# A change to a kernel

A Trainium2 kernel in raw Bass. Each change is traced through the code before it is run; then its result is given, and at the end why.

## The inputs

From the reference program:

~~~python
kernel_name = 'mk_recurrent_d1_jaxref_r4_57ef6a'
~~~

The reference program's inputs, by name, type and shape:

~~~text
L0_attn_x: float32 [4, 1024, 256]
L0_attn_Wq: float32 [256, 1024]
L0_attn_bq: float32 [1024]
L0_attn_Wkv: float32 [256, 256]
L0_attn_bkv: float32 [256]
L0_attn_Wo: float32 [1024, 256]
L0_ffn_router_w: float32 [256, 8]
L0_ffn_router_b: float32 [8]
L0_ffn_w1: float32 [8, 256, 1024]
L0_ffn_b1: float32 [8, 1024]
L0_ffn_w2: float32 [8, 1024, 256]
L0_ffn_b2: float32 [8, 256]
~~~

## The kernel

This version passes the check below. Parts that the changes do not touch are left out, as marked.

~~~python
from contextlib import ExitStack
import numpy as np
import concourse.bass as bass
from concourse import mybir
F32, F16, BF16, I32, U32 = (mybir.dt.float32, mybir.dt.float16, mybir.dt.bfloat16, mybir.dt.int32,
                            mybir.dt.uint32)
ALU, ACT, AX = mybir.AluOpType, mybir.ActivationFunctionType, mybir.AxisListType
ds = bass.ds
P = 128
WS = 64.0
EPS = 1e-5
MASKED = -3.0e38
FAR = -3.0e38
HEADS, HD = 8, 128
# ... lines 15 to 50 left out
def build(nc, x, wq, bq, wkv, bkv, wo, rw, rb, w1, b1, w2, b2, cst, pe, out):
    NB_, T, D = x.shape
    N = NB_ * T
    NT = N // P
    E, _, H = w1.shape
    DC, HT = D // P, H // P
# ... lines 57 to 59 left out
    UNITS = 2 * N // P + E - 1
    NBLK = UNITS - TWIN
    C_TH, C_BL = C_E + E, C_E + E + 2 * MOST
    C_FU = C_BL + UNITS
    C_LN, C_TK = C_FU + NBLK, C_FU + NBLK + P
    C_TRI = C_TK + NT
    TRI = (NT + 1) * E
    CW = C_TRI + NT * E // P * TRI
    SC = float(HD) ** -0.25
    SLOTS = UNITS * P
    W1, W2 = DC * H, HT * D
    WE = 2 * W1 + 2 * W2
    B_Q, B_K = E * HT, E * HT + HEADS
    PIECES = 8
# ... lines 74 to 77 left out
    xp_d = nc.dram_tensor("xn_split", (N, 2 * D), F16, kind="Internal").ap()
    xp_v = xp_d.rearrange("(n p) d -> p n d", p=P)
    rows_d = nc.dram_tensor("expert_rows", (SLOTS, 2 * D), F16, kind="Internal").ap()
    y_d = nc.dram_tensor("expert_outputs", (SLOTS, D), F32, kind="Internal").ap()
    y_v = y_d.rearrange("(k p) d -> p k d", p=P)
    xT_d = nc.dram_tensor("xn_turned", (NB_ - 1, P, QT * 2 * DC * P), F16, kind="Internal").ap()
    wo_d = nc.dram_tensor("wo_split", (P, 2, HEADS, D), F16, kind="Internal").ap()
    def tensors(ctx):
        def pb(name, shape, dt):
            return ctx.enter_context(nc.psum_tensor(name, shape, dt))
        def sem(name):
            return ctx.enter_context(nc.semaphore(name))
        return pb, sem
# ... lines 91 to 95 left out
    bias = kept.take("bias", [P, E * HT + HEADS + 2], F32)
    id16 = kept.take("id16", [P, P], F16)
# ... lines 98 to 100 left out
    wkv_p = kept.take("wkv_p", [P, 2, DC, 2 * HD], F16)
# ... lines 102 to 104 left out
    rowx = [moe.take(f"rowx{i}", [P, 2 * D], F16) for i in range(4)]
    bxT = [moe.take(f"bxT{i}", [P, 2, 2 * DC, P], F16) for i in range(3)]
    table_at = moe.at - 2 * 2 * 2 * DC * P * 2
    w_at = moe.at
    w_p = moe.take("w_p", [P, E * WE], F16)
    y = [moe.take(f"y{i}", [P, 2, D], F32) for i in range(3)]
    wo_b = moe.take("wo_b", [P, 2, 2, D], F16)
# ... lines 112 to 117 left out
    x_all = raw.take("a_x_all", [P, NT, D], F32)
# ... lines 119 to 122 left out
    xTb_next = top.take("xTb_next", [P, QT, 2 * DC, P], F16)
    wq_late = top.take("wq_late", [P, 2 * DC * HEADS * HD], F16)
# ... lines 125 to 136 left out
    ld = [whole.enter_context(nc.semaphore(f"rows_in{i}")) for i in range(3)]
    eu_ = whole.enter_context(nc.semaphore("e_up"))
# ... lines 139 to 162 left out
    def load(eng, n):
        if n >= 3:
            eng.wait_ge(eu_, 4 * (n - 3) + 4)
        for t, m in enumerate(places_of(n)):
# ... lines 167 to 170 left out
    def stage(eng, p):
# ... lines 172 to 178 left out
        elif p >= WO:
            eng.dma_start(pair, wo[(p - WO) * 2 * P:(p - WO + 1) * 2 * P, :].rearrange("(g p) d -> p g d", p=P)).then_inc(wl[p % 2], 16)
        elif p >= WQ:
            eng.dma_start(flat, wq[c * P:(c + 1) * P, g * 512:(g + 1) * 512]).then_inc(wl[p % 2], 16)
        elif part < 4:
# ... lines 184 to 186 left out
    def halves(p):
# ... lines 188 to 192 left out
        if p >= WQ:
            at = part // 2 * HEADS * HD + part % 2 * 512
            low = DC * HEADS * HD
            return wq_late[:, at:at + 512], wq_late[:, low + at:low + at + 512], 0
# ... lines 197 to 202 left out
    def split(eng, p):
# ... lines 204 to 210 left out
        eng.tensor_scalar(full, full, WS, 1.0, ALU.mult, ALU.mult).then_inc(ws_, 1)
# ... lines 212 to 214 left out
        eng.tensor_tensor(lo, full, hi, ALU.subtract).then_inc(wd_, 1)
# ... lines 216 to 218 left out
    def first_low(eng, q):
        hi, lo, _ = halves(q)
        eng.wait_ge(wh0_, q + 1)
        eng.scalar_tensor_tensor(lo, raw_of(q), WS, hi, ALU.mult, ALU.subtract).then_inc(wd_, 1)
# ... lines 223 to 231 left out
GROUP_OF = {u: (i, sum(w + 1 for w in g[:g.index(u)]) * P) for i, g in enumerate(GROUPS) for u in g}
TURNED_ORDER = (1, 3, 0, 2, 4)
GROUP_AT = {i: sum(2 * (u + 1) for g in TURNED_ORDER[:x] for u in GROUPS[g]) for x, i in enumerate(TURNED_ORDER)}
# ... lines 235 to 237 left out
class Jobs:
    def __init__(self, heads):
        self.at, self.order, self.bank = {}, [], []
        for k in range(5 * heads):
            n, i = k // 5, k % 5
            b = n // HEADS
            job, bank = None, "J"
            if n == 0:
                job, bank = (("V", 0, 0), ("V", 0, 1), ("Q", 2, 0), ("Q", 2, 1), None)[i], ("J", "O0", "O1", "J", "")[i]
            elif i in (0, 2) and n + 2 < heads:
                job = ("Q", n + 2, i // 2)
            elif i == 1 and n % HEADS >= 4 and HEADS * (b + 1) < heads:
                job, bank = ("KKVV"[n % HEADS - 4], b + 1, n % 2), "S"
            if job:
                self.at[k] = len(self.order)
                self.order.append(job)
                self.bank.append(bank)
    def issued(self, k):
        return sum(1 for s in self.at if s < k)
    def turned(self, q):
        return sum(1 for p in range(q + 1) if self.order[p][0] != "V")
    def freed(self, q):
        return max((p + 1 for p in range(q) if self.bank[p] == self.bank[q]), default=0)
    def count(self, kind, m):
        return self.order.index((kind, m, 1)) + 1
def routing(v, ctx, sem, psU):
    T, QT, D, DC, E, NT, NBLK, UNITS, MOST, TWIN = (v[k] for k in ("T", "QT", "D", "DC", "E", "NT", "NBLK", "UNITS", "MOST", "TWIN"))
    SC, HT, PIECES, CW, C_TH, C_BL, C_FU, C_LN, C_TK, C_TRI, TRI = (v[k] for k in ("SC", "HT", "PIECES", "CW", "C_TH", "C_BL", "C_FU", "C_LN", "C_TK", "C_TRI", "TRI"))
    pos, who, gate, blk_e, bias, id16, idb, maskb, pe_sb = (v[k] for k in (
        "pos", "who", "gate", "blk_e", "bias", "id16", "idb", "maskb", "pe_sb"))
    xf, xp_v, xT_d, xTb_next, xs_, wh0_, halves = (v[k] for k in ("xf", "xp_v", "xT_d", "xTb_next", "xs_", "wh0_", "halves"))
# ... lines 269 to 275 stand in the diff
    w_raw = v["w_raw"]
    def sb(name, shape, dt):
        return area.take("a_" + name, shape, dt)
    c_sb = sb("tables", [P, CW], F32)
    x_all = v["x_all"]
    xp = sb("xp", [P, NT, 2, D], F16)
    xT = sb("xT", [P, NT - QT, 2 * DC, P], F16)
    dead = Arena(v["nc"], v["x_at"])
    oh_r = dead.take("a_oh_r", [P, CHUNKS, P, PER], F16)
    assert dead.at <= v["x_at"] + NT * D * 2
    oh_q = sb("oh_q", [P, CHUNKS, UNITS, PER], F16)
    L, L2, slot = (sb(s, [P, NT, E], F32) for s in ("L", "L2", "slot"))
    both, oh = (sb(s, [P, 2, NT, E], F32) for s in ("both", "oh"))
    cand, oh0, oh1 = both[:, 0], oh[:, 0], oh[:, 1]
    tri16 = sb("tri16", [P, PARTS, TRI], F16)
    tot16 = sb("tot16", [P, PARTS * P], F16)
    over = Arena(v["nc"], v["table_at"])
    lane16 = over.take("a_lane16", [P, P, PER], F16)
    unit16 = over.take("a_unit16", [P, UNITS, PER], F16)
    assert over.at <= v["w_at"]
    ids16 = sb("ids16", [P, NT], F16)
    r16 = sb("r16", [P, COLS], F16)
    q16 = sb("q16", [P, COLS], F16)
    up16 = sb("up16", [P, P], F16)
    one16 = sb("one16", [P, P], F16)
    brow = sb("brow", [ROWS, P], F32)
    rbb = sb("rbb", [P, E], F32)
    eps = sb("eps", [P, 1], F32)
    rw_s = sb("rw_s", [P, DC, E], F32)
    rw_p = sb("rw_p", [P, 2, DC, E], F16)
    st = sb("st", [P, NT, 6], F32)
    mv = sb("mv", [P, NT, 2], F32)
    rs = sb("rs", [P, 4, NT], F32)
    M16 = sb("M16", [P, NT * E], F16)
    m_ = [sb(f"m{i}", [P, NT], F32) for i in range(2)]
    at_ = sb("at", [P, 2, NT], F32)
    ix = [at_[:, i] for i in range(2)]
    ex = sb("ex", [P, 3, NT], F32)
    se = [sb(f"scane{i}", [P, 2, E], F32) for i in range(2)]
    nbl = sb("nbl", [P, 2, E], F32)
    q_i = sb("q_i", [P, 2, NT], U32)
    cmpb = sb("cmpb", [P, max(NBLK, 2 * MOST) * E], F32)
    bf = sb("bf", [P, 2, NBLK], F32)
    ends, lim, move, last = (sb(s, [P, E], F32) for s in ("ends", "lim", "move", "last"))
    first = sb("first", [P, 1], F32)
    assert area.at <= v["top_at"]
    lanes, units, ids = c_sb[:, C_LN:C_LN + P], c_sb[:, C_BL:C_BL + UNITS], c_sb[:, C_TK:C_TK + NT]
    flat = [psU[i][:, :, :].rearrange("p a n -> p (a n)") for i in range(6)]
    turn_bank, psX, psJ = flat[:4], flat[4], flat[5]
    psL = psX[:, 0:NT * E]
# ... lines 326 to 331 stand in the diff
    (s_b, s_bz, s_rh, s_rl, s_lg, s_ch, s_pos, s_diff, s_pick, s_tot, s_t16, s_cnt, s_e, s_oh, s_sp) = map(sem, (
        "bias_turned", "bias_kept", "rw_hi", "rw_lo", "logits", "chain", "slots_known",
        "top_diff", "picked", "totals", "totals_kept", "counted", "exp_diff", "one_hot", "slots_placed"))
    def before(p, some):
        return sum(1 for i in range(p + 1) if i in some)
# ... lines 337 to 354 stand in the diff
                        at = (4 * t + 2 * h + c) * P
                        mm = eng.transpose(bank[:, at:at + P], xp[:, 2 * p + t, h, c * P:(c + 1) * P], id16[:, :])
# ... lines 357 to 364 stand in the diff
                    for c in range(DC):
                        mm = eng.matmul(psL[:, t * E:(t + 1) * E], turned(p)[:, i, 2 * a + c, :], rw_p[:, b, c, :],
                                        start=(k == 0), stop=(k == 3 * DC - 1))
                        k += 1
            if p == TWOS - 1:
                mm.then_inc(s_lg, 1)
        def counts():
            eng.wait_ge(s_one, 1)
            eng.wait_ge(s_pick, 1)
            for h in range(PARTS):
                mm = eng.matmul(psJ[:, h * P:(h + 1) * P], M16[:, h * P:(h + 1) * P], one16[:, :], start=True, stop=True)
            mm.then_inc(s_tot, 1)
            eng.wait_ge(s_tab, 4)
            eng.wait_ge(s_t16, 1)
            for h in range(PARTS):
                eng.matmul(psR, tot16[:, h * P:(h + 1) * P], tri16[:, h, :], start=(h == 0), stop=False)
            eng.matmul(psR[:, 0:NT * E], up16[:, :], M16[:, :], start=False, stop=True).then_inc(s_cnt, 1)
        def place(s):
            eng.wait_ge(s_oh, s + 1)
            for j in range(PER):
                mm = eng.matmul(psJ[:, 0:UNITS], oh_r[:, s, :, j], oh_q[:, s, :, j],
                                start=(s == 0 and j == 0), stop=(s == CHUNKS - 1 and j == PER - 1))
# ... lines 387 to 399 stand in the diff
        counts()
        for s in range(CHUNKS):
# ... lines 402 to 413 stand in the diff
        eng.dma_start(c_sb[:, 0:C_TRI], cst[:, 0:C_TRI]).then_inc(s_c, 16)
        for dst, src in ((rw_s[:, :, :], rw.rearrange("(c p) e -> p c e", p=P)),
                         (rbb[:, :], rb.partition_broadcast(P)),
                         (brow[0:E * HT, :], b1.rearrange("e (h p) -> (e h) p", p=P)),
                         (brow[E * HT:E * HT + HEADS, :], bq.rearrange("(h p) -> h p", p=P)),
                         (brow[E * HT + HEADS:, :], bkv.rearrange("(h p) -> h p", p=P))):
            eng.dma_start(dst, src).then_inc(s_br, 16)
        eng.dma_start(c_sb[:, C_TRI:], cst[:, C_TRI:]).then_inc(s_ct, 16)
        eng.wait_ge(s_z, 1)
        eng.activation(ex[:, 2, 0:1], eps[:, :], ACT.Sqrt)
        eng.wait_ge(s_c, 16)
        for dst, src in ((id16[:, :], c_sb[:, 0:P]), (idb[:, :], c_sb[:, 0:P]), (maskb[:, :], c_sb[:, P:2 * P]),
                         (up16[:, :], c_sb[:, 2 * P:3 * P])):
# ... lines 427 to 449 stand in the diff
                         (unit16[:, :, :], units.unsqueeze(2).to_broadcast([P, UNITS, PER])), (ids16[:, :], ids)):
            eng.activation(dst, src, ACT.Copy).then_inc(s_tab, 1)
        for q in range(PIECES):
            weights(q)
        eng.wait_ge(s_diff, 1)
        eng.activation(ex[:, 0, :], ex[:, 2, :], ACT.Exp).then_inc(s_e, 1)
        for q in range(PIECES, 2 * PIECES):
            weights(q)
        eng.dma_start(pe_sb[:, :], pe).then_inc(s_pe, 16)
        eng.wait_ge(s_pe, 16)
    def on_vector(eng):
        n_ch = [0]
        def step(ins):
            n_ch[0] += 1
            ins.then_inc(s_ch, 1)
        def link(ins):
            step(ins)
            eng.wait_ge(s_ch, n_ch[0])
        def stats(g):
            eng.wait_ge(s_x[g], 16)
            for n in range(4 * g, 4 * g + 4):
                eng.bn_stats(st[:, n, :], x_all[:, n, :]).then_inc(s_bn, 1)
        def variance(n1, sl):
            eng.wait_ge(s_bn, n1)
            step(eng.tensor_tensor(mv[:, sl, 0], st[:, sl, 1], st[:, sl, 4], ALU.add))
            step(eng.tensor_tensor(rs[:, 1, sl], st[:, sl, 1], st[:, sl, 4], ALU.subtract))
            link(eng.tensor_tensor(rs[:, 2, sl], st[:, sl, 2], st[:, sl, 5], ALU.add))
            step(eng.tensor_scalar(mv[:, sl, 0], mv[:, sl, 0], 0.5, None, ALU.mult))
            link(eng.tensor_tensor(rs[:, 1, sl], rs[:, 1, sl], rs[:, 1, sl], ALU.mult))
            link(eng.tensor_scalar(rs[:, 1, sl], rs[:, 1, sl], 0.25, None, ALU.mult))
            eng.scalar_tensor_tensor(mv[:, sl, 1], rs[:, 2, sl], 1.0 / D, rs[:, 1, sl], ALU.mult, ALU.add).then_inc(s_var, 1)
        def rstd(k, sl):
            eng.wait_ge(s_sd, k)
            step(eng.tensor_scalar(rs[:, 1, sl], mv[:, sl, 1], EPS, None, ALU.add))
            link(eng.reciprocal(rs[:, 2, sl], rs[:, 0, sl]))
            link(eng.tensor_tensor(rs[:, 3, sl], rs[:, 2, sl], rs[:, 2, sl], ALU.mult))
            link(eng.tensor_tensor(rs[:, 3, sl], rs[:, 3, sl], rs[:, 1, sl], ALU.mult))
            link(eng.tensor_scalar(rs[:, 3, sl], rs[:, 3, sl], -0.5, 1.5, ALU.mult, ALU.add))
            eng.tensor_tensor(rs[:, 0, sl], rs[:, 2, sl], rs[:, 3, sl], ALU.mult).then_inc(s_rs, 1)
            eng.wait_ge(s_rs, k)
        def normal(p):
            for t in (2 * p, 2 * p + 1):
                a = eng.tensor_scalar(x_all[:, t, :], x_all[:, t, :], mv[:, t, 0:1], rs[:, 0, t:t + 1], ALU.subtract, ALU.mult)
            a.then_inc(s_xn, 1)
        def low(p):
            sl = slice(2 * p, 2 * p + 2)
            eng.wait_ge(s_xh, p + 1)
# ... lines 497 to 508 stand in the diff
        cnt = psR[:, NT * E:(NT + 1) * E]
        def choose(i):
            src, hot = ((L, oh0), (L2, oh1))[i]
            if i == 0:
                eng.wait_ge(s_lg, 1)
                link(eng.scalar_tensor_tensor(L[:, :, :], psL.rearrange("p (n e) -> p n e", e=E), 1.0 / WS,
                                              rbb[:, :].unsqueeze(1).to_broadcast([P, NT, E]), ALU.mult, ALU.add))
            link(eng.tensor_reduce(m_[i][:, :], src[:, :, :], AX.X, ALU.max))
            link(eng.tensor_tensor(cand[:, :, :], src[:, :, :], wide_e(m_[i][:, :]), ALU.is_lt))
            link(eng.scalar_tensor_tensor(cand[:, :, :], cand[:, :, :], float(E), numbers, ALU.mult, ALU.add))
            link(eng.tensor_reduce(ix[i][:, :], cand[:, :, :], AX.X, ALU.min))
            link(eng.tensor_tensor(hot[:, :, :], numbers, wide_e(ix[i][:, :]), ALU.is_equal))
            if i == 0:
                link(eng.scalar_tensor_tensor(L2[:, :, :], oh0[:, :, :], FAR, L[:, :, :], ALU.mult, ALU.add))
            else:
                eng.tensor_tensor(M16[:, :].rearrange("p (n e) -> p n e", e=E), oh0[:, :, :], oh1[:, :, :],
                                  ALU.add).then_inc(s_pick, 1)
                eng.tensor_tensor(ex[:, 2, :], m_[1][:, :], m_[0][:, :], ALU.subtract).then_inc(s_diff, 1)
        def gates():
            eng.wait_ge(s_e, 1)
            link(eng.tensor_scalar(ex[:, 1, :], ex[:, 0, :], 1.0, None, ALU.add))
            link(eng.reciprocal(gate[:, 0, :], ex[:, 1, :]))
            step(eng.tensor_tensor(gate[:, 1, :], ex[:, 0, :], gate[:, 0, :], ALU.mult))
        def blocks():
            cm = cmpb[:, 0:2 * MOST * E].rearrange("p (j e k) -> p j e k", j=2, e=E)
            eng.wait_ge(s_cnt, 1)
            for j in range(2):
                link(eng.tensor_tensor(cm[:, j], c_sb[:, C_TH + j * MOST:C_TH + (j + 1) * MOST].unsqueeze(1).to_broadcast([P, E, MOST]),
                                       cnt.unsqueeze(2).to_broadcast([P, E, MOST]), ALU.is_lt))
            link(eng.tensor_reduce(nbl[:, :, :], cm, AX.X, ALU.add))
            link(eng.tensor_tensor(nbl[:, 0, :], nbl[:, 0, :], nbl[:, 1, :], ALU.subtract))
# ... lines 540 to 543 left out
            step(eng.tensor_scalar(first[:, :], se[1][:, 1, E - 1:E], 2.0, 2.0 * TWIN, ALU.mult, ALU.max))
            step(eng.tensor_scalar(ends[:, :], se[1][:, 1, :], 2.0, None, ALU.mult))
            step(eng.tensor_scalar(lim[:, :], nbl[:, 1, :], float(BLK), None, ALU.mult))
            link(eng.tensor_tensor(se[0][:, :, :], se[1][:, :, :], nbl[:, :, :], ALU.subtract))
            link(eng.scalar_tensor_tensor(move[:, :], se[0][:, 0, :], first[:, :], ends[:, :], ALU.add, ALU.subtract))
        def ranks():
# ... lines 550 to 552 left out
            step(eng.scalar_tensor_tensor(slot[:, :, :], row(se[0][:, 1, :]), float(BLK), rank, ALU.mult, ALU.add))
            link(eng.tensor_tensor(cand[:, :, :], rank, row(lim[:, :]), ALU.is_ge))
            link(eng.tensor_tensor(cand[:, :, :], cand[:, :, :], row(move[:, :]), ALU.mult))
            link(eng.scalar_tensor_tensor(slot[:, :, :], cand[:, :, :], float(P), slot[:, :, :], ALU.mult, ALU.add))
        def slots():
            link(eng.tensor_tensor(both[:, :, :, :], oh[:, :, :, :], slot[:, :, :].unsqueeze(1).to_broadcast([P, 2, NT, E]), ALU.mult))
            link(eng.tensor_reduce(at_[:, :, :], both[:, :, :, :], AX.X, ALU.add))
            link(eng.tensor_copy(pos[:, :, :], at_[:, :, :]))
            link(eng.tensor_scalar(q_i[:, :, :], pos[:, :, :], 7, None, ALU.logical_shift_right))
            link(eng.tensor_copy(q16[:, :], q_i[:, :, :].rearrange("p i n -> p (i n)")))
            eng.scalar_tensor_tensor(r16[:, :], q16[:, :], -float(P), at_[:, :, :].rearrange("p i n -> p (i n)"),
                                     ALU.mult, ALU.add).then_inc(s_pos, 1)
            eng.wait_ge(s_pos, 1)
        def owners():
            cb = cmpb[:, 0:NBLK * E].rearrange("p (k e) -> p k e", e=E)
            ones = NBLK - TWIN
            step(eng.tensor_scalar(last[:, :], se[1][:, 0, :], first[:, :], None, ALU.add))
            link(eng.tensor_tensor(cb, c_sb[:, C_FU:C_FU + NBLK].unsqueeze(2).to_broadcast([P, NBLK, E]),
                                   ends[:, :].unsqueeze(1).to_broadcast([P, NBLK, E]), ALU.is_ge))
            link(eng.tensor_reduce(bf[:, 0, :], cb, AX.X, ALU.add))
            link(eng.tensor_tensor(cb[:, 0:ones], c_sb[:, C_FU + TWIN:C_FU + NBLK].unsqueeze(2).to_broadcast([P, ones, E]),
                                   last[:, :].unsqueeze(1).to_broadcast([P, ones, E]), ALU.is_ge))
            step(eng.tensor_reduce(bf[:, 1, TWIN:], cb[:, 0:ones], AX.X, ALU.add))
            link(eng.scalar_tensor_tensor(bf[:, 0, :], bf[:, 0, :], float(E), bf[:, 0, :], ALU.is_lt, ALU.mult))
            link(eng.tensor_tensor(bf[:, 0, TWIN:], bf[:, 0, TWIN:], bf[:, 1, TWIN:], ALU.add))
            eng.tensor_scalar(blk_e[:, :], bf[:, 0, :], float(E - 1), None, ALU.min).then_inc(v["own_"], 1)
        def one_hots(s):
            at = slice(s * PER, (s + 1) * PER)
            step(eng.tensor_tensor(oh_r[:, s], lane16[:, :, :], r16[:, at].unsqueeze(1).to_broadcast([P, P, PER]), ALU.is_equal))
            link(eng.tensor_tensor(oh_q[:, s], unit16[:, :, :], q16[:, at].unsqueeze(1).to_broadcast([P, UNITS, PER]),
                                   ALU.is_equal))
            c = s * PER % NT
            eng.tensor_tensor(oh_q[:, s], oh_q[:, s], ids16[:, c:c + PER].unsqueeze(1).to_broadcast([P, UNITS, PER]),
                              ALU.mult).then_inc(s_oh, 1)
        for g in range(4):
            stats(g)
# ... lines 589 to 613 stand in the diff
        eng.tensor_copy(tot16[:, :], psJ[:, 0:PARTS * P]).then_inc(s_t16, 1)
        gates()
        blocks()
        ranks()
        slots()
        eng.wait_ge(s_tab, 4)
        for s in range(CHUNKS):
            one_hots(s)
        eng.wait_ge(s_sp, 1)
        eng.tensor_scalar(who[:, :], psJ[:, 0:UNITS], float(T * 2), None, ALU.add).then_inc(v["who_"], 1)
        owners()
        for q in range(PIECES):
            v["first_low"](eng, q)
# ... lines 627 to 632 stand in the diff
            v["gather"](eng, n)
    def on_sync(eng):
        for g in range(LOADS):
            eng.dma_start(x_all[:, 4 * g:4 * g + 4, :], xf[:, 4 * g:4 * g + 4, :]).then_inc(s_x[g], 16)
        eng.wait_ge(s_x[5], 16)
# ... lines 638 to 643 stand in the diff
        low_done(eng, TWOS - 1)
        eng.dma_start(w_raw[1][:, 0:4, :].rearrange("p (c g) n -> p c (g n)", c=DC), w1[1].rearrange("(c p) n -> p c n", p=P)).then_inc(s_w[2], 16)
        eng.dma_start(w_raw[1][:, 4:8, :].rearrange("p q (g d) -> p (q g) d", d=D), w2[1].rearrange("(g p) d -> p g d", p=P)).then_inc(s_w[3], 16)
# ... lines 647 to 652 stand in the diff
            eng.dma_start(xT_d[b], xT[:, b * QT:(b + 1) * QT].rearrange("p t h n -> p (t h n)")).then_inc(v["xk_"], 16)
        for n in range(2):
            v["straight"](eng, n)
    return on_tensor, on_scalar, on_vector, on_gpsimd, on_sync
def experts(v, ctx, sem, psU, psY):
    D, DC, E, HT, H, W1, W2, WE, NBLK, UNITS = (v[k] for k in ("D", "DC", "E", "HT", "H", "W1", "W2", "WE", "NBLK", "UNITS"))
    blk_e, bias, w_p, bxT, b2, y_v, ld, up_ = (v[k] for k in ("blk_e", "bias", "w_p", "bxT", "b2", "y_v", "ld", "eu_"))
    st_, TWIN = v["st_"], v["TWIN"]
    units_of, loaded = v["units_of"], v["loaded"]
    FIRST = v["FIRST"]
    wd_, PIECES, AHEAD, QT, y_o, y = (v[k] for k in ("wd_", "PIECES", "AHEAD", "QT", "y_o", "y"))
    R, U, PAIR = 2 * P, 6, HT // 2
    area = Arena(v["nc"], v["moe_at"])
    sb = area.take
    b2b = sb("b2b", [P, E * D], F32)
    h32 = [sb(f"h32_{i}", [P, 2, R], F32) for i in range(4)]
    hp = [sb(f"hp{i}", [P, 2, HT, R], F16) for i in range(2)]
    assert area.at <= v["top_at"]
    b_l = sem("b2_in")
    (rl_, hh_, hl_, dn_, yb_) = map(sem, ("e_relu", "e_hi", "e_lo", "e_down", "e_rows"))
    def expert(eng, n):
        b = v["ORDER"][n]
        return eng.value_load(blk_e[0:1, b:b + 1], min_val=0, max_val=E - 1)
    def on_sync(eng):
        for n in range(2, 4):
            v["straight"](eng, n)
        for n in range(4, AHEAD):
            v["keep"](eng, n)
# ... lines 681 to 693 left out
    def on_tensor(eng):
# ... lines 695 to 706 left out
        def down(n, t, g, k):
            a, b = PASSES[k]
            mm = eng.matmul(psY[n % 2][:, t, :], hp[n % 2][:, a, g, t * P:(t + 1) * P],
                            weight(n, 2 * W1 + (2 * g + b) * D, D),
                            start=(g == 0 and k == 0), stop=(g == HT - 1 and k == 2))
            if t == len(units_of(n)) - 1 and g == HT - 1 and k == 2:
# ... lines 713 to 720 left out
        for n in range(NBLK + 1):
# ... lines 722 to 733 left out
            for g in range(HT):
# ... lines 735 to 742 left out
                for k in range(3 * DC):
# ... lines 744 to 747 left out
                    elif n and k % 2:
# ... lines 749 to 752 left out
    def on_scalar(eng):
# ... lines 754 to 758 left out
        for n in range(NBLK):
            e = expert(eng, n)
            rows = len(units_of(n)) * P
            for q in range(PAIR):
# ... lines 763 to 766 left out
                for g in range(2):
                    a = eng.activation(h32[w % 4][:, g, 0:rows], psU[w % U][:, g, 0:rows], ACT.Relu,
                                       bias=bias[:, ds(e * HT + 2 * q + g, 1)], scale=1.0 / WS)
# ... lines 770 to 778 left out
    def on_vector(eng):
        def split(n, q):
# ... lines 781 to 784 left out
            sl, rows = slice(2 * q, 2 * q + 2), slice(0, len(units_of(n)) * P)
            full, hi, lo = h32[w % 4][:, :, rows], hp[n % 2][:, 0, sl, rows], hp[n % 2][:, 1, sl, rows]
            eng.tensor_copy(hi, full).then_inc(hh_, 1)
            eng.wait_ge(hh_, w + 1)
            eng.tensor_tensor(lo, full, hi, ALU.subtract).then_inc(hl_, 1)
        def rows(n):
# ... lines 791 to 797 left out
            eng.scalar_tensor_tensor(y[n % 3][:, 0:tiles, :], psY[n % 2][:, 0:tiles, :], 1.0 / WS,
                                     b2b[:, ds(e * D, D)].unsqueeze(1).to_broadcast([P, tiles, D]),
                                     ALU.mult, ALU.add).then_inc(yb_, 1)
# ... lines 801 to 822 left out
def front(nc, v):
    with ExitStack() as ctx:
        def sem(name):
            return ctx.enter_context(nc.semaphore(name))
        psU = [ctx.enter_context(nc.psum_tensor(f"psU{i}", [P, 2, 2 * P], F32)) for i in range(6)]
        psY = [ctx.enter_context(nc.psum_tensor(f"psY{i}", [P, 2, 2 * P], F32)) for i in range(2)]
        route, expert = routing(v, ctx, sem, psU), experts(v, ctx, sem, psU, psY)
# ... lines 830 to 850 left out
def attention(nc, v):
    T, QT, D, DC, E, NT, NBLK, UNITS = (v[k] for k in ("T", "QT", "D", "DC", "E", "NT", "NBLK", "UNITS"))
    SC, HT, B_Q, B_K, W1, W2, WE, PIECES = (v[k] for k in ("SC", "HT", "B_Q", "B_K", "W1", "W2", "WE", "PIECES"))
    pos, gate, bias, idb, maskb, pe_sb = (v[k] for k in ("pos", "gate", "bias", "idb", "maskb", "pe_sb"))
# ... lines 855 to 861 left out
    turn_of = {c: s for s, c in enumerate(seq)}
    with ExitStack() as ctx:
# ... lines 864 to 866 left out
        def sem(name):
            return ctx.enter_context(nc.semaphore("b_" + name))
# ... lines 869 to 871 left out
        kp = [sb(f"kp{i}", [P, 2, T], F16) for i in range(2)]
        vp = [sb(f"vp{i}", [P, 2, QT, HD], F16) for i in range(2)]
        xr = [sb(f"x_row{i}", [P, D], F32) for i in range(3)]
        xTb = [v["xTb_next"], sb("xTb_other", [P, QT, 2 * DC, P], F16)]
        wo_p = sb("wo", [P, 2, HEADS, D], F16)
        q_at = area.at
        Q = [sb(f"Q{i}", [P, 2, T], F16) for i in range(3)]
        ph = [sb(f"ph{i}", [P, 2 * T], F16) for i in range(4)]
# ... lines 880 to 883 left out
        outs = [sb(f"outs{i}", [P, 2, HEADS, T], F16) for i in range(2)]
        pT = sb("pT", [P, QT * (QT + 1), P], F16)
# ... lines 886 to 894 left out
        psJ = pb("psJ", [P, 512], F32)
        row_bank = [psS[0][:, 0, :], psS[0][:, 1, :], psS[1][:, 0, :], psS[1][:, 1, :]]
        pre_bank = [psS[1][:, 0, :], psS[1][:, 1, :], psS[2][:, 0, :], psJ[:, :], psO[0][:, :], psO[1][:, :]]
        job_bank = {"J": psJ[:, :], "O0": psO[0][:, :], "O1": psO[1][:, :], "S": psS[2][:, 0, :]}
        (pm_, pt_, pa_, pl_, sc_, mx_, ex_, rc_, ha_, lo_, pv_, ah_, al_, jm_, jp_, jh_, jl_, om_, ob_, of_) = map(sem, (
            "pre_matmul", "pre_unscaled", "pre_hi", "pre_lo", "scores", "maxima", "exponentials", "reciprocals", "p_hi", "p_lo",
            "values", "o_hi", "o_lo", "job_matmul", "job_pe", "job_hi", "job_lo", "o_rows", "bank_rows", "bank_out"))
        tp = [sem(f"turned{i}") for i in range(4)]
        xl = [sem(f"xT_in{i}") for i in range(2)]
        yl = [sem(f"y_in{i}") for i in range(3)]
        xq = [sem(f"x_in{i}") for i in range(3)]
        xo = [sem(f"x_out{i}") for i in range(3)]
        u0_, f_, th_, G_, ot_, oa_, xf_, fo_, fl_, wol = map(sem, (
# ... lines 908 to 916 left out
        def _(eng):
# ... lines 918 to 924 left out
            def project(kind, m, j, bank):
# ... lines 926 to 929 left out
                if kind == "V":
                    for t in range(4):
                        mm = proj(bank[:, t * P:(t + 1) * P], lambda a, c: xb[:, 4 * j + t, 2 * a + c, :],
# ... lines 933 to 936 left out
                return proj(bank.rearrange("p (t n) -> p t n", n=P), w, lambda a, c: xb[:, 4 * j:4 * j + 4, 2 * a + c, :])
            def scores(n, i):
# ... lines 939 to 949 left out
                if i == 4 and k - 3 in jobs.at and jobs.bank[jobs.at[k - 3]] == "S":
                    eng.wait_ge(jl_, jobs.at[k - 3] + 1)
                kb = kp[n // HEADS % many]
                for u in GROUPS[i]:
                    o = GROUP_OF[u][1]
                    w_all = (u + 1) * P
                    for lo in range(0, w_all, 512):
# ... lines 957 to 959 left out
                        for kk, (a, c) in enumerate(PASSES):
# ... lines 961 to 965 left out
            def values(n, s):
# ... lines 967 to 977 left out
                for j in range(u + 1):
                    for kk, (a, c) in enumerate(PASSES):
# ... lines 980 to 982 left out
                for kk, (a, c) in enumerate(PASSES):
# ... lines 984 to 986 left out
            def o_tile(c):
# ... lines 988 to 993 left out
                for h in range(HEADS):
                    for kk, (a, e) in enumerate(PASSES):
                        mm = eng.matmul(psJ[:, 0:D], outs[b % many][:, a, h, t * P:(t + 1) * P], wo_p[:, e, h, :],
                                        start=(h == 0 and kk == 0), stop=(h == HEADS - 1 and kk == 2))
                mm.then_inc(om_, 1)
            def rows_out(j, h0, h1):
                ob = outs[(NH // HEADS - 1) % many]
                for i in (2 * j, 2 * j + 1):
                    dst = row_bank[j][:, (i % 2) * D:(i % 2 + 1) * D]
                    for h in range(h0, h1):
                        for kk, (a, e) in enumerate(PASSES):
# ... lines 1005 to 1009 left out
            for c, (kind, m, j) in enumerate((("K", 0, 0), ("K", 0, 1), ("Q", 0, 0), ("Q", 0, 1), ("Q", 1, 0), ("Q", 1, 1))):
                project(kind, m, j, pre_bank[c]).then_inc(pm_, 1)
            for n in range(NH):
                for i in range(5):
# ... lines 1014 to 1017 left out
                    if k in jobs.at:
# ... lines 1019 to 1021 left out
                        if jobs.bank[q] == "S":
                            eng.wait_ge(ex_, 5 * n)
                        if n == 0:
                            eng.wait_ge(pl_, {"J": 4, "O0": 5, "O1": 6}[jobs.bank[q]])
                        if i == 0 and n >= HEADS + 2:
                            eng.wait_ge(ot_, n - HEADS - 1)
                        project(*jobs.order[q], job_bank[jobs.bank[q]]).then_inc(jm_, 1)
# ... lines 1029 to 1052 left out
        def _(eng):
            def expo(k):
# ... lines 1055 to 1057 left out
                for x, u in enumerate(GROUPS[k % 5]):
                    i, o, w = wide(u)
                    at = 2 * (k % 4) + x
                    a = eng.activation(pr[k % 3][:, o:o + w], psS[BUF[i]][:, :, :].rearrange("p a n -> p (a n)")[:, o:o + w], ACT.Exp,
                                       bias=nmax[:, at:at + 1], accum_out=rsum[:, at:at + 1])
                a.then_inc(ex_, 1)
            def o_high(n, half):
# ... lines 1065 to 1067 left out
                eng.activation(o_half(n, half, 0), o_bank[half], ACT.Identity, bias=bias[:, B_V:B_V + 1]).then_inc(ah_, 1)
            def job_high(q):
                kind, m, j = jobs.order[q]
                bank = job_bank[jobs.bank[q]]
                if kind == "V":
                    eng.wait_ge(jm_, q + 1)
                    eng.activation(vp[m % many][:, 0, 4 * j:4 * j + 4, :], bank.rearrange("p (t n) -> p t n", n=P),
                                   ACT.Copy, scale=1.0 / WS).then_inc(jh_, 1)
                else:
                    dst, col = (kp[m % many], B_K) if kind == "K" else (Q[m % 3], B_Q + m % HEADS)
                    eng.wait_ge(jp_, jobs.turned(q))
                    eng.activation(dst[:, 0, j * 512:(j + 1) * 512], bank, ACT.Identity,
                                   bias=bias[:, col:col + 1]).then_inc(jh_, 1)
            def high(k):
                eng.wait_ge(rc_, k + 1)
                if k >= 4:
                    eng.wait_ge(tp[k % 4], landed(k - 4))
                for x, u in enumerate(GROUPS[k % 5]):
                    _, o, w = wide(u)
                    at = 2 * (k % 4) + x
                    a = eng.activation(ph[k % 4][:, 2 * o:2 * o + w], pr[k % 3][:, o:o + w], ACT.Copy, scale=rrec[:, at:at + 1])
                a.then_inc(ha_, 1)
            def weigh(c):
# ... lines 1091 to 1094 left out
                eng.activation(fb[s % 2][:, :], yg[s % 3][:, 0, :], ACT.Copy, scale=gate[:, 0, c:c + 1]).then_inc(u0_, 1)
# ... lines 1096 to 1100 left out
            def tanh(c):
                s = turn_of[c]
                eng.wait_ge(f_, s + 1)
                eng.activation(thb[s % 2][:, :], fb[s % 2][:, :], ACT.Tanh, scale=0.5).then_inc(th_, 1)
            for c, (kind, m, j) in enumerate((("K", 0, 0), ("K", 0, 1), ("Q", 0, 0), ("Q", 0, 1), ("Q", 1, 0), ("Q", 1, 1))):
                eng.wait_ge(pt_, c + 1)
                dst, col = (kp[0], B_K) if kind == "K" else (Q[m], B_Q + m)
                eng.activation(dst[:, 0, j * 512:(j + 1) * 512], pre_bank[c], ACT.Identity,
                               bias=bias[:, col:col + 1]).then_inc(pa_, 1)
            for k in range(LAST + 2):
# ... lines 1111 to 1113 left out
                if 1 <= k <= LAST:
                    high(k - 1)
# ... lines 1116 to 1131 left out
        def _(eng):
            def unscale(c, j):
                eng.wait_ge(pm_, c + 1)
                eng.scalar_tensor_tensor(pre_bank[c], pre_bank[c], SC / WS, pe_sb[:, j * 512:(j + 1) * 512],
                                         ALU.mult, ALU.add).then_inc(pt_, 1)
            def pre_low(c, dst, col, j):
                eng.wait_ge(pa_, c + 1)
                eng.scalar_tensor_tensor(dst[:, 1, j * 512:(j + 1) * 512], pre_bank[c], bias[:, col:col + 1],
                                         dst[:, 0, j * 512:(j + 1) * 512], ALU.add, ALU.subtract).then_inc(pl_, 1)
            def maxima(k):
                eng.wait_ge(sc_, k + 1)
                for x, u in enumerate(GROUPS[k % 5]):
# ... lines 1144 to 1148 left out
            def job_positions(q):
                kind, m, j = jobs.order[q]
                if kind != "V":
                    bank = job_bank[jobs.bank[q]]
                    eng.wait_ge(jm_, q + 1)
                    eng.scalar_tensor_tensor(bank, bank, SC / WS, pe_sb[:, j * 512:(j + 1) * 512],
                                             ALU.mult, ALU.add).then_inc(jp_, 1)
            def job_low(q):
                kind, m, j = jobs.order[q]
                bank = job_bank[jobs.bank[q]]
                eng.wait_ge(jh_, q + 1)
                if kind == "V":
                    sl = slice(4 * j, 4 * j + 4)
                    eng.scalar_tensor_tensor(vp[m % many][:, 1, sl, :], bank.rearrange("p (t n) -> p t n", n=P), 1.0 / WS,
                                             vp[m % many][:, 0, sl, :], ALU.mult, ALU.subtract).then_inc(jl_, 1)
                else:
                    dst, col = (kp[m % many], B_K) if kind == "K" else (Q[m % 3], B_Q + m % HEADS)
                    sl = slice(j * 512, (j + 1) * 512)
                    eng.scalar_tensor_tensor(dst[:, 1, sl], bank, bias[:, col:col + 1], dst[:, 0, sl],
                                             ALU.add, ALU.subtract).then_inc(jl_, 1)
            def reciprocals(k):
                eng.wait_ge(ex_, k + 1)
                at = slice(2 * (k % 4), 2 * (k % 4) + len(GROUPS[k % 5]))
                eng.reciprocal(rrec[:, at], rsum[:, at]).then_inc(rc_, 1)
            def low(k):
                eng.wait_ge(ha_, k + 1)
                for x, u in enumerate(GROUPS[k % 5]):
                    _, o, w = wide(u)
                    at = 2 * (k % 4) + x
                    a = eng.scalar_tensor_tensor(ph[k % 4][:, 2 * o + w:2 * o + 2 * w], pr[k % 3][:, o:o + w], rrec[:, at:at + 1],
                                                 ph[k % 4][:, 2 * o:2 * o + w], ALU.mult, ALU.subtract)
                a.then_inc(lo_, 1)
            def o_low(n, half):
                eng.wait_ge(ah_, 2 * n + half + 1)
                eng.scalar_tensor_tensor(o_half(n, half, 1), o_bank[half], bias[:, B_V:B_V + 1], o_half(n, half, 0),
                                         ALU.add, ALU.subtract).then_inc(al_, 1)
            def whole_f(c):
                s = turn_of[c]
                eng.wait_ge(u0_, s + 1)
                eng.scalar_tensor_tensor(fb[s % 2][:, :], yg[s % 3][:, 1, :], gate[:, 1, c:c + 1], fb[s % 2][:, :],
                                         ALU.mult, ALU.add).then_inc(f_, 1)
            def gated(c):
# ... lines 1191 to 1195 left out
                eng.scalar_tensor_tensor(dst, thb[s % 2][:, :], 1.0, fb[s % 2][:, :], ALU.add, ALU.mult).then_inc(G_, 1)
            def o_gated(c):
# ... lines 1198 to 1200 left out
                eng.scalar_tensor_tensor(g, psJ[:, 0:D], 0.5 / WS, g, ALU.mult, ALU.mult).then_inc(ot_, 1)
# ... lines 1202 to 1207 left out
            for k in range(LAST + 2):
# ... lines 1209 to 1221 left out
                if k >= 2:
                    low(k - 2)
# ... lines 1224 to 1228 left out
            def closing(s):
# ... lines 1230 to 1232 left out
                eng.scalar_tensor_tensor(g, row_bank[j], 0.5 / WS, g, ALU.mult, ALU.mult).then_inc(of_, 1)
# ... lines 1234 to 1247 left out
        def _(eng):
# ... lines 1249 to 1259 left out
            for i, o in enumerate(v["y_o"]):
# ... lines 1261 to 1275 left out
        def _(eng):
            def turn(k):
                i, n = k % 5, k // 5
                eng.wait_ge(lo_, k + 1)
                if n:
                    eng.wait_ge(pv_, 4 * (n - 1) + (1, 2, 3, 4, 4)[i])
                at, blocks = GROUP_AT[i], sum(2 * (u + 1) for u in GROUPS[i])
                eng.dma_start_transpose(pT[:, at:at + blocks, :], ph[k % 4][:, 0:blocks * P]).then_inc(tp[k % 4], 16)
# ... lines 1284 to 1292 left out
            for i, o in enumerate(v["y_o"]):
                eng.wait_ge(o, 16 * len(range(i, NBLK, 3)))
            for k in range(LAST + 2):
                n, i = k // 5, k % 5
                if k >= 2:
                    turn(k - 2)
# ... lines 1299 to 1318 left out
def kernel(**inputs):
# ... lines 1320 to 1328 left out
    shape = tuple(inputs["L0_attn_x"].shape)
# ... lines 1330 to 1335 left out
~~~

## The check

Each version is built for the chip and then run in the instruction-level simulator with its race detector on. The run must end, and the outputs must be finite and agree with the reference within bounds. A version can fail by a data race, a semaphore race, a deadlock, NaN or inf, wrong values, a read of memory that it has not written, or a refusal by the build. The simulator fills memory that was never written with NaN and refuses most reads of bytes that still belong to an earlier tile.

## Change 1, to the kernel above

~~~diff
--- before.py
+++ after.py
@@ -269,7 +269,9 @@
     bq, bkv, rw, rb, w1, b1, w2, cst, pe = (v[k] for k in ("bq", "bkv", "rw", "rb", "w1", "b1", "w2", "cst", "pe"))
     COLS, PER, HALF = 2 * NT, 8, NT // 2
     CHUNKS, TWOS, LOADS = COLS // PER, NT // 2, 8
-    OUT_DVE = (TWOS - 3, TWOS - 1)
+    BY_DMA = tuple(range(0, TWOS - 2, 2))
+    BY_PE = tuple(p for p in range(TWOS) if p not in BY_DMA)
+    OUT_DVE = (TWOS - 2,)
     PARTS = NT * E // P
     ROWS = E * HT + HEADS + 2
     area = Arena(v["nc"], v["raw_end"])
@@ -326,6 +328,8 @@
     psR = psX[:, 0:(NT + 1) * E]
     s_x = [sem(f"x_loaded{i}") for i in range(LOADS)]
     s_w = [sem(f"w_in{i}") for i in range(4)]
+    s_dt = [sem(f"turned_by_dma{i}") for i in range(4)]
+    s_xp = sem("xn_by_pool")
     (s_c, s_ct, s_br, s_pe, s_z, s_one, s_bn, s_var, s_sd, s_rs, s_xn, s_xh, s_ld, s_t, s_ea, s_ed, s_cc, s_tab) = map(sem, (
         "tables_in", "prefix_table_in", "biases_in", "positions_in", "zeroed", "ones", "stats", "variance", "std", "rstd",
         "xn", "xn_hi", "xn_lo", "turned", "out_by_act", "out_by_dve", "casts", "tables_cast"))
@@ -337,18 +341,21 @@
     def turned(p):
         return xTb_next[:, 2 * p:2 * p + 2] if p < QT // 2 else xT[:, 2 * p - QT:2 * p - QT + 2]
     def out_done(eng, p):
-        if p in OUT_DVE:
+        if p in BY_DMA:
+            eng.wait_ge(s_dt[p // 2 % 4], 16 * (p // 8 + 1))
+        elif p in OUT_DVE:
             eng.wait_ge(s_ed, before(p, OUT_DVE))
         else:
-            eng.wait_ge(s_ea, p + 1 - before(p, OUT_DVE))
+            eng.wait_ge(s_ea, before(p, BY_PE) - before(p, OUT_DVE))
     def low_done(eng, p):
         eng.wait_ge(s_ld, p + 1)
     def on_tensor(eng):
-        def turn(p):
+        def turn(e):
+            p = BY_PE[e]
             low_done(eng, p)
-            if p >= 4:
-                out_done(eng, p - 4)
-            bank = turn_bank[p % 4].bitcast(F16)
+            if e >= 4:
+                out_done(eng, BY_PE[e - 4])
+            bank = turn_bank[e % 4].bitcast(F16)
             for t in range(2):
                 for h in range(2):
                     for c in range(DC):
@@ -357,8 +364,6 @@
             mm.then_inc(s_t, 1)
         def logits(p):
             out_done(eng, p)
-            if p == 0:
-                eng.wait_ge(s_rl, 1)
             for i in range(2):
                 t, k = 2 * p + i, 0
                 for a, b in PASSES:
@@ -387,13 +392,17 @@
             if s == CHUNKS - 1:
                 mm.then_inc(s_sp, 1)
         eng.wait_ge(s_cc, 4)
-        for p in range(TWOS):
-            turn(p)
-            if p == 3:
+        eng.wait_ge(s_rl, 1)
+        for e in range(len(BY_PE)):
+            turn(e)
+            if e == 1:
                 eng.wait_ge(s_br, 80)
                 eng.transpose(psJ[:, 0:ROWS], brow[:, :], c_sb[0:ROWS, 0:ROWS]).then_inc(s_b, 1)
-            if p >= 2:
-                logits(p - 2)
+            if 1 <= e <= 7:
+                logits(BY_PE[e - 1])
+            if e >= 2 and e - 2 < len(BY_DMA) - 1:
+                logits(BY_DMA[e - 2])
+        logits(BY_DMA[-1])
         logits(TWOS - 2)
         logits(TWOS - 1)
         eng.wait_ge(s_bz, 3)
@@ -402,12 +411,19 @@
             place(s)
     def on_scalar(eng):
         def high(p):
-            eng.wait_ge(s_xn, p + 1)
+            if p < TWOS // 2:
+                eng.wait_ge(s_xp, p + 1)
+            else:
+                eng.wait_ge(s_xn, p - TWOS // 2 + 1)
             sl = slice(2 * p, 2 * p + 2)
             eng.activation(xp[:, sl, 0, :], x_all[:, sl, :], ACT.Copy).then_inc(s_xh, 1)
         def out(p):
             eng.wait_ge(s_t, p + 1)
-            eng.activation(turned(p).rearrange("p t h n -> p (t h n)"), turn_bank[p % 4].bitcast(F16), ACT.Copy).then_inc(s_ea, 1)
+            eng.activation(turned(p).rearrange("p t h n -> p (t h n)"), turn_bank[BY_PE.index(p) % 4].bitcast(F16), ACT.Copy).then_inc(s_ea, 1)
+        def root(k):
+            sl = slice(k * HALF, (k + 1) * HALF)
+            eng.wait_ge(s_var, k + 1)
+            eng.activation(rs[:, 0, sl], mv[:, sl, 1], ACT.Sqrt, bias=eps[:, :]).then_inc(s_sd, 1)
         def weights(q):
             eng.wait_ge(s_w[q // 4], 16)
             eng.activation(halves(q)[0], v["raw_of"](q), ACT.Copy, scale=WS).then_inc(wh0_, 1)
@@ -427,23 +443,22 @@
             eng.activation(dst, src, ACT.Copy).then_inc(s_cc, 1)
         eng.wait_ge(s_br, 80)
         eng.activation(rw_p[:, 0], rw_s[:, :, :], ACT.Copy, scale=WS).then_inc(s_rh, 1)
-        for k in range(2):
-            sl = slice(k * HALF, (k + 1) * HALF)
-            for p in range(k * TWOS // 2, (k + 1) * TWOS // 2):
-                if p == k * TWOS // 2:
-                    eng.wait_ge(s_var, k + 1)
-                    eng.activation(rs[:, 0, sl], mv[:, sl, 1], ACT.Sqrt, bias=eps[:, :]).then_inc(s_sd, 1)
-                high(p)
-                if p >= 2 and p - 2 not in OUT_DVE:
-                    out(p - 2)
-                if p == 7:
-                    eng.wait_ge(s_b, 1)
-                    eng.activation(bias[:, 0:E * HT], psJ[:, 0:E * HT], ACT.Copy).then_inc(s_bz, 1)
-                    eng.activation(bias[:, E * HT:ROWS - 1], psJ[:, E * HT:ROWS - 1], ACT.Copy, scale=SC).then_inc(s_bz, 1)
-                    eng.activation(bias[:, ROWS - 1:], psJ[:, ROWS - 1:ROWS], ACT.Copy).then_inc(s_bz, 1)
-        for p in (TWOS - 2, TWOS - 1):
-            if p not in OUT_DVE:
-                out(p)
+        behind = {7: 1, 8: 3, 9: 5, 11: 7, 13: 9, 15: 11}
+        root(0)
+        for p in range(6):
+            high(p)
+        root(1)
+        for p in range(6, TWOS):
+            high(p)
+            if p in behind:
+                out(behind[p])
+            if p == 9:
+                eng.wait_ge(s_b, 1)
+                eng.activation(bias[:, 0:E * HT], psJ[:, 0:E * HT], ACT.Copy).then_inc(s_bz, 1)
+                eng.activation(bias[:, E * HT:ROWS - 1], psJ[:, E * HT:ROWS - 1], ACT.Copy, scale=SC).then_inc(s_bz, 1)
+                eng.activation(bias[:, ROWS - 1:], psJ[:, ROWS - 1:ROWS], ACT.Copy).then_inc(s_bz, 1)
+        out(TWOS - 3)
+        out(TWOS - 1)
         eng.wait_ge(s_ct, 16)
         for dst, src in ((tri16[:, :, :], c_sb[:, C_TRI:].rearrange("p (h t) -> p h t", t=TRI)),
                          (lane16[:, :, :], lanes.unsqueeze(2).to_broadcast([P, P, PER])),
@@ -497,12 +512,7 @@
             eng.tensor_tensor(xp[:, sl, 1, :], x_all[:, sl, :], xp[:, sl, 0, :], ALU.subtract).then_inc(s_ld, 1)
         def out(p):
             eng.wait_ge(s_t, p + 1)
-            eng.tensor_copy(turned(p).rearrange("p t h n -> p (t h n)"), turn_bank[p % 4].bitcast(F16)).then_inc(s_ed, 1)
-        def after(p):
-            if 0 <= p - 1 < TWOS:
-                low(p - 1)
-            if p - 3 in OUT_DVE:
-                out(p - 3)
+            eng.tensor_copy(turned(p).rearrange("p t h n -> p (t h n)"), turn_bank[BY_PE.index(p) % 4].bitcast(F16)).then_inc(s_ed, 1)
         def wide_e(a):
             return a.unsqueeze(2).to_broadcast([P, NT, E])
         numbers = c_sb[:, 3 * P:3 * P + E].unsqueeze(1).to_broadcast([P, NT, E])
@@ -589,25 +599,20 @@
         variance(HALF, slice(0, HALF))
         stats(4)
         rstd(1, slice(0, HALF))
-        for p in range(4):
-            normal(p)
-            after(p)
         for g in (5, 6, 7):
             stats(g)
-            if g == 5:
-                eng.wait_ge(s_rh, 1)
-                eng.scalar_tensor_tensor(rw_p[:, 1], rw_s[:, :, :], WS, rw_p[:, 0], ALU.mult, ALU.subtract).then_inc(s_rl, 1)
-            normal(g - 1)
-            after(g - 1)
         variance(NT, slice(HALF, NT))
-        normal(7)
-        after(7)
+        eng.wait_ge(s_rh, 1)
+        eng.scalar_tensor_tensor(rw_p[:, 1], rw_s[:, :, :], WS, rw_p[:, 0], ALU.mult, ALU.subtract).then_inc(s_rl, 1)
+        for p in range(4):
+            low(p)
         rstd(2, slice(HALF, NT))
         for p in range(8, TWOS):
             normal(p)
-            after(p)
-        for p in range(TWOS, TWOS + 3):
-            after(p)
+            low(p - 4)
+        for p in range(TWOS - 4, TWOS):
+            low(p)
+        out(TWOS - 2)
         choose(0)
         choose(1)
         eng.wait_ge(s_tot, 1)
@@ -627,6 +632,11 @@
     def on_gpsimd(eng):
         eng.memset(eps[:, :], EPS).then_inc(s_z, 1)
         eng.memset(one16[:, :], 1.0).then_inc(s_one, 1)
+        eng.wait_ge(s_rs, 1)
+        for p in range(TWOS // 2):
+            for t in (2 * p, 2 * p + 1):
+                a = eng.tensor_scalar(x_all[:, t, :], x_all[:, t, :], mv[:, t, 0:1], rs[:, 0, t:t + 1], ALU.subtract, ALU.mult)
+            a.then_inc(s_xp, 1)
         eng.wait_ge(xs_, 64)
         eng.wait_ge(v["who_"], 1)
         for n in range(4):
@@ -638,6 +648,12 @@
         eng.dma_start(w_raw[0][:, 0:4, :].rearrange("p (c g) n -> p c (g n)", c=DC), w1[0].rearrange("(c p) n -> p c n", p=P)).then_inc(s_w[0], 16)
         eng.wait_ge(s_x[7], 16)
         eng.dma_start(w_raw[0][:, 4:8, :].rearrange("p q (g d) -> p (q g) d", d=D), w2[0].rearrange("(g p) d -> p g d", p=P)).then_inc(s_w[1], 16)
+        for d, p in enumerate(BY_DMA):
+            low_done(eng, p)
+            if d >= 4:
+                eng.wait_ge(s_dt[d % 4], 16 * (d // 4))
+            eng.dma_start_transpose(turned(p).rearrange("p t h n -> p (t h) n"),
+                                    xp[:, 2 * p:2 * p + 2].rearrange("p t h d -> p (t h d)")).then_inc(s_dt[d % 4], 16)
         for g in range(4):
             low_done(eng, 4 * g + 3)
             eng.dma_start(xp_v[:, g * QT:(g + 1) * QT, :], xp[:, g * QT:(g + 1) * QT].rearrange("p n h d -> p n (h d)")).then_inc(xs_, 16)
@@ -647,6 +663,7 @@
         for p in range(v["FIRST"], v["FIRST"] + 2):
             v["stage"](eng, p)
         for b in range(3):
+            out_done(eng, 4 * b + 4)
             out_done(eng, 4 * b + 5)
             out_done(eng, 4 * b + 6)
             out_done(eng, 4 * b + 7)
~~~

### Trace

1. Hunks in order.
 - Constants: `BY_DMA`, `BY_PE`, `OUT_DVE` replace the old `OUT_DVE`.
 - New semaphores: `s_dt[0..3]`, `s_xp`.
 - `out_done` gets three branches; PE `turn(e)` maps to `p = BY_PE[e]`, bank `e % 4`.
 - `logits` loses its `s_rl` wait.
 - PE main loop: `s_rl` wait hoisted, turns run over `BY_PE`, `logits` order rearranged.
 - ACT: `high` waits `s_xp` or `s_xn`; `out` indexes the bank by `BY_PE.index(p) % 4`; `root` added; loop driven by `behind`.
 - DVE: `out` has the new bank index; `after` removed; stats, `low` and `normal` reordered.
 - GpSimd: normalises tiles 0 to 15 of `x_all`, increments `s_xp`.
 - SP: seven transposing DMAs from `xp` to `turned(p)`, plus one more `out_done` before each `xT_d` store.

2. Sizes. The sync store uses `range(3)` for `xT_d` of size NB_-1, so there are 4 sequences. The projections take two 512-column halves, so T = 1024, QT = 8, NT = 32, TWOS = 16, HALF = 16. The 512-column reshapes of DC = 2 blocks agree with D = 256. `BY_DMA` = 0,2,4,6,8,10,12. `BY_PE` = 1,3,5,7,9,11,13,14,15, nine entries. `OUT_DVE` = (14,).

3. Are the thresholds in `out_done` right? DMA side: p=0 gives `s_dt[0]` at 16, p=6 gives `s_dt[3]` at 16, p=8 gives `s_dt[0]` at 32, p=12 gives `s_dt[2]` at 32. These match the issue order `s_dt[d % 4]`, and the guard `eng.wait_ge(s_dt[d % 4], 16 * (d // 4))` keeps one DMA in flight per semaphore. ACT side: p=1 gives 1, p=3 gives 2, p=13 gives 7, p=15 gives 9-1 = 8; ACT issues 1,3,5,7,9,11,13,15. DVE side: p=14 gives 1. All match.

4. Is the DMA transpose legal? It is issued from SP, dtype F16, SBUF destination, 128 partitions, source [128, 1024], destination [128, 8, 128]. The Trainium skill, on DMA, asks for HWDGE, a 2-byte dtype, an SBUF destination and a partition count that is a multiple of 16; all hold. Source bytes `xp` are complete through `low_done(eng, p)`, since `low(p)` waits `s_xh` and increments `s_ld`. Only SP issues transposes in these lines of routing, so there is one stream.

5. Is the GpSimd normalisation ordered? It waits `s_rs >= 1`, which `rstd(1, slice(0, HALF))` increments after variance and statistics of tiles 0 to 15. It works on SBUF only. `rstd(2, ...)` writes `rs` columns 16 onward, which are disjoint. ACT `high(p)` for p<8 waits `s_xp >= p+1`, and DVE `low(p)` waits `s_xh >= p+1`, so `x_all` is read after its write. For p=8, ACT waits `s_xn >= 1`, met by `normal(8)`. For p=15 it waits 8, and `normal` runs 8 to 15, eight increments. This part is sound.

6. DVE order against ACT: after variance 2, DVE runs `low(0..3)`, needing `high(0..3)`, which ACT issues after `root(0)` alone. `root(1)` comes after `high(5)` and waits `s_var >= 2`, already incremented by then. `rstd(2)` then gets `s_sd = 2`. The hoisted `s_rl` wait is met on DVE before `low(0)`, with `s_rh` coming from ACT before `root(0)`. No cycle arises here.

7. Now the count on `s_t`. Each `turn(e)` ends in `mm.then_inc(s_t, 1)`, once per call. Previously there were sixteen calls with e equal to p. Now there are nine, so `s_t` is e+1 after turn e and ends at 9. The consumers still read `eng.wait_ge(s_t, p + 1)` in both `out` functions; the diff leaves that line as context and changes only the bank index. Does the wait still name a reachable value? For `out(15)` it asks 16 and for `out(14)` it asks 15, against a maximum of 9. Neither can be met. Nothing else printed increments `s_t`: the DMA turns increment `s_dt`.

8. The earliest block, by hand.
 - PE e=0: turn p=1, bank 0, `s_t` = 1.
 - PE e=1: turn p=3, bank 1, `s_t` = 2; then the `brow` transpose into `psJ` after `s_br >= 80`; then `logits(BY_PE[0])` = `logits(1)`, waiting `s_ea >= 1`. ACT, after `high(7)`, runs `out(1)`, waiting `s_t >= 2`. Met, so `s_ea` = 1.
 - PE e=2: turn p=5, bank 2, `s_t` = 3; then `logits(BY_PE[1])` = `logits(3)`, whose `out_done` waits `s_ea >= 2`.
 - ACT after `high(8)` runs `out(3)`, which waits `s_t >= 4`. The fourth increment is from turn e=3, behind `logits(3)` in PE program order.

 PE waits on ACT's second increment, and ACT waits on PE's fourth. This is a closed cycle.

9. Could another route raise `s_ea`? Its only printed increment is in ACT `out`, in the order 1, 3, 5 and so on. ACT executes its waits in program order, so nothing passes `out(3)`. The cycle does not depend on timing.

10. Even without that cycle the same line would block: `out(5)` follows `high(9)` and asks `s_t >= 6`, that is turn p=11, which needs `low(11)`, hence `high(11)`, which stands behind `out(5)` on ACT.

11. Does something fail before the stall? `out(1)` reads bank 0 after `s_t >= 2`, later than its producer's increment of 1, so it is ordered. Bank reuse at e=4 is not reached. `psJ` is written once before `s_b`; the ACT copy stands at p=9, beyond the stall. `rw_p` is read after the `s_rl` wait, and `s_rl` follows `s_rh`, covering both halves. No access before the stall was found unordered.

12. Remaining places. The removed `after` took `low` and `out` calls with it; `low(0..15)` are all reissued: 0-3, then 4-11 paired with `normal(8..15)`, then 12-15. The PE list of `logits` covers 1,3,5,7,9,11,13, then DMA ones 0 to 10, then 12, 14, 15: complete. The sync stores for b=0 wait 4 to 7, b=1 wait 8 to 11 and b=2 wait 12 to 15, covering the stored slices.

13. Weighing. The orderings for the pool work, the DMA turns and the `out_done` thresholds hold. The unchanged `s_t` threshold does not match nine turns, and it stops PE and ACT on every schedule at `logits(3)` and `out(3)`. The forecast is a deadlock.

Verdict before the run: it deadlocks (chance of passing: 2 in 100).

### Result

The version deadlocked.

~~~text
DeadlockException: Deadlock detected!
simulate(): machine quiescent with 64 timeline(s) still parked — deadlock:
  core 0 I-16653: parked on SemWait { wait: SyncWait { sync_type: semaphore, id: 156, ant_name: Some("turned"), wait_mode: sem_ge_imm, wait_value: Some(4), wait_reg: None }, receive_overhead_ns: 8 }
  core 0 I-176: parked on SemWait { wait: SyncWait { sync_type: semaphore, id: 157, ant_name: Some("out_by_act"), wait_mode: sem_ge_imm, wait_value: Some(2), wait_reg: None }, receive_overhead_ns: 29 }
[cut]
~~~

## Trying a fix

Steps 7 and 8 found this fault. I-16653 awaits "turned" at 4, the `out(3)` wait; I-176 awaits "out_by_act" at 2, the wait of `logits(3)`. The message is cut after these. The repair must count turns in `BY_PE` order in both `out` functions, DVE's included.

~~~diff
--- before.py
+++ after.py
@@ -419,5 +419,5 @@
             eng.activation(xp[:, sl, 0, :], x_all[:, sl, :], ACT.Copy).then_inc(s_xh, 1)
         def out(p):
-            eng.wait_ge(s_t, p + 1)
+            eng.wait_ge(s_t, BY_PE.index(p) + 1)
             eng.activation(turned(p).rearrange("p t h n -> p (t h n)"), turn_bank[BY_PE.index(p) % 4].bitcast(F16), ACT.Copy).then_inc(s_ea, 1)
         def root(k):
@@ -512,5 +512,5 @@
             eng.tensor_tensor(xp[:, sl, 1, :], x_all[:, sl, :], xp[:, sl, 0, :], ALU.subtract).then_inc(s_ld, 1)
         def out(p):
-            eng.wait_ge(s_t, p + 1)
+            eng.wait_ge(s_t, BY_PE.index(p) + 1)
             eng.tensor_copy(turned(p).rearrange("p t h n -> p (t h n)"), turn_bank[BY_PE.index(p) % 4].bitcast(F16)).then_inc(s_ed, 1)
         def wide_e(a):
~~~

Each wait now names its own turn: ACT asks 1 to 7 and 9, DVE asks 8, and nine turns supply them. Tracing PE, ACT, DVE and SP to the end finds no further cycle: `out(11)` follows `high(15)`, and its turn needs only `low(11)` and earlier copies. Bank reuse still waits four turns back. The remaining risk is a hidden fault in the transposing DMAs or in memory shared with left-out lines, which looks small. Chance of passing: 87 in 100.

The patched version passed the check.

The pass confirms both waits together; neither hunk was run alone, and the patched version was not run on a chip. The patch cures the fault and gives up nothing of the change: all seven DMA turns and the Pool normalisation remain. One forecast claim is false: for `out(11)`, "its turn needs only `low(11)` and earlier copies". Turn e=5 also stands behind `logits(4)` on PE, which waits for `s_dt[2]`, a DMA turn.

## Why change 1 failed

The rule comes from the code: a wait must name a value that its increments reach without passing through the waiter. In the kernel before the change there were sixteen turns with e equal to p, so `p + 1` was exact. By the code a chip would hang too, as the same waits are in the program; not run.

The trace in hindsight. The forecast was right, and steps 7 and 8 decided it. Step 6 is false in "already incremented by then": ACT's `high(0)` to `high(5)` wait only on `s_xp`, and Pool starts after `s_rs >= 1`, so nothing orders the second `s_var` increment before `root(1)`. `root(1)` simply waits for it, and DVE's second `variance` waits on no ACT work beyond `root(0)`, so no cycle follows. The patched version leaves the transposing DMAs, the Pool normalisation and the `out_done` counts unchanged and passes, which settles those doubts for the simulator only. The further blocks named in steps 7 and 10 come from the same `p + 1`, and the patched version does not have them.

To carry over. When part of a loop's producers moves to another engine and the rest are renumbered, recompute every wait on their semaphore from the new issue index, as well as the bank index beside it.
